# Spilling the edge codes to DRAM: one DMA per supertile on the scalar queue instead of four on the sync queue

A Trainium2 kernel in raw Bass, reviewed for correctness before it was run.

## The reference

~~~python
import numpy as np
import jax
import jax.numpy as jnp
def _softmax(x, axis=-1):
    return jax.nn.softmax(x, axis=axis)
def _gelu(x):
    return jax.nn.gelu(x, approximate=True)
def _silu(x):
    return jax.nn.silu(x)
def _sigmoid(x):
    return jax.nn.sigmoid(x)
def _layernorm(x, axis=-1, eps=1e-05):
    m = jnp.mean(x, axis=axis, keepdims=True)
    v = jnp.var(x, axis=axis, keepdims=True)
    return (x - m) / jnp.sqrt(v + eps)
def _scatter_add(tgt, idx, src, axis=0):
    return tgt.at[idx].add(src)
def _segment_sum(src, seg, n):
    return jax.ops.segment_sum(src, seg, n)
kernel_name = 'mk_adj_ffn_d1_adj_r2_529861'
def setup_inputs(seed: int=0):
    np.random.seed(seed)
    _w = jnp.asarray
    def _rec_inputs():
        import jax
        import jax.numpy as jnp
        _gk = jax.random.key(seed)
        x = -0.0005207 + 1.001 * jax.random.normal(jax.random.fold_in(_gk, 1), (4096, 128), jnp.float32)
        _a = jax.random.bernoulli(jax.random.fold_in(_gk, 2), 0.00390625, (4096, 4096))
        _a = jnp.logical_or(_a, jnp.eye(4096, dtype=bool))
        _af = _a.astype(jnp.float32)
        adj = _af
        return (x, adj)
    x, adj = _rec_inputs()
    def _L0_gnn_setup():
        import jax, jax.numpy as jnp
        import numpy as np
        N = 4096
        F = 128
        NEG_INF = -9000000000000000.0
        ALPHA = 0.2
        THRESH = 1e-06
        key = jax.random.key(seed)
        k1, k2, k3, k4 = jax.random.split(key, 4)
        x = jax.random.normal(k1, (N, F), jnp.float32)
        h0 = jax.random.normal(k2, (N, F), jnp.float32)
        limit = float(np.sqrt(6.0 / (2 * F + 1)) * 1.414)
        a = jax.random.uniform(k3, (2 * F, 1), jnp.float32, -limit, limit)
        temp = jnp.zeros((5,), jnp.float32)
        adj = jax.random.bernoulli(k4, 0.005, (N, N)).astype(jnp.float32)
        adj = jnp.maximum(adj, jnp.eye(N, dtype=jnp.float32))
        return {'x': x, 'h0': h0, 'a': a, 'temp': temp, 'adj': adj, 'l': 1}
    _L0_gnn_all = _L0_gnn_setup()
    _L0_gnn_in = {k: v for k, v in _L0_gnn_all.items() if k in ('h0', 'a', 'temp')}
    del _L0_gnn_all
    def _L0_ffn_setup():
        import jax, jax.numpy as jnp
        import numpy as np
        D_MODEL = 128
        D_STATE = 64
        D_CONV = 4
        EXPAND = 2
        HEADDIM = 64
        D_INNER = EXPAND * D_MODEL
        NHEADS = D_INNER // HEADDIM
        CONV_DIM = D_INNER + 2 * D_STATE
        D_IN_PROJ = 2 * D_INNER + 2 * D_STATE + NHEADS
        CHUNK = 128
        EPS = 1e-05
        def segsum(a):
            T = a.shape[-1]
            cs = jnp.cumsum(a, axis=-1)
            ss = cs[..., :, None] - cs[..., None, :]
            mask = jnp.tril(jnp.ones((T, T), dtype=bool))
            return jnp.where(mask, ss, -jnp.inf)
        def mamba2_block(x, W_in, conv_w, conv_b, dt_bias, A_log, D, norm_w, W_out, W_lin, b_lin):
            Bsz, L, _ = x.shape
            zxbcdt = x @ W_in
            z, xBC, dt = jnp.split(zxbcdt, [D_INNER, D_INNER + CONV_DIM], axis=-1)
            xp = jnp.pad(xBC, ((0, 0), (D_CONV - 1, 0), (0, 0)))
            conv = conv_b + sum((xp[:, k:k + L, :] * conv_w[:, k] for k in range(D_CONV)))
            xBC = jax.nn.silu(conv)
            xh, Bmat, Cmat = jnp.split(xBC, [D_INNER, D_INNER + D_STATE], axis=-1)
            dt = jax.nn.softplus(dt + dt_bias)
            A = -jnp.exp(A_log)
            nc = L // CHUNK
            xh = xh.reshape(Bsz, nc, CHUNK, NHEADS, HEADDIM)
            Bc = Bmat.reshape(Bsz, nc, CHUNK, D_STATE)
            Cc = Cmat.reshape(Bsz, nc, CHUNK, D_STATE)
            dtc = dt.reshape(Bsz, nc, CHUNK, NHEADS)
            dA = jnp.einsum('bclh,h->bhcl', dtc, A)
            A_cum = jnp.cumsum(dA, axis=-1)
            Lmat = jnp.exp(segsum(dA))
            xdt = xh * dtc[..., None]
            Y_diag = jnp.einsum('bcln,bcsn,bhcls,bcshp->bclhp', Cc, Bc, Lmat, xdt)
            decay_states = jnp.exp(A_cum[..., -1:] - A_cum)
            states = jnp.einsum('bcln,bhcl,bclhp->bchpn', Bc, decay_states, xdt)
            chunk_decay = jnp.exp(A_cum[..., -1])
            def step(h, inp):
                s, d = inp
                return (h * d[..., None, None] + s, h)
            _, prevs = jax.lax.scan(step, jnp.zeros_like(states[:, 0]), (jnp.moveaxis(states, 1, 0), jnp.moveaxis(chunk_decay, 2, 0)))
            prevs = jnp.moveaxis(prevs, 0, 1)
            Y_off = jnp.einsum('bcln,bchpn,bhcl->bclhp', Cc, prevs, jnp.exp(A_cum))
            Y = (Y_diag + Y_off + xh * D[:, None]).reshape(Bsz, L, D_INNER)
            Y = Y * jax.nn.silu(z)
            Y = Y * jax.lax.rsqrt(jnp.mean(Y * Y, axis=-1, keepdims=True) + EPS) * norm_w
            out = Y @ W_out
            return out @ W_lin + b_lin
        key = jax.random.key(seed)
        ks = jax.random.split(key, 12)
        B, L = (8, 2048)
        def gauss(k, shape, scale):
            return jax.random.normal(k, shape, dtype=jnp.float32) * scale
        return {'x': gauss(ks[0], (B, L, D_MODEL), 1.0), 'W_in': gauss(ks[1], (D_MODEL, D_IN_PROJ), D_MODEL ** (-0.5)), 'conv_w': gauss(ks[2], (CONV_DIM, D_CONV), 0.3), 'conv_b': gauss(ks[3], (CONV_DIM,), 0.1), 'dt_bias': jax.random.uniform(ks[4], (NHEADS,), minval=-4.0, maxval=-1.0), 'A_log': jnp.log(jax.random.uniform(ks[5], (NHEADS,), minval=1.0, maxval=16.0)), 'D': jnp.ones((NHEADS,), jnp.float32), 'norm_w': jnp.ones((D_INNER,), jnp.float32), 'W_out': gauss(ks[6], (D_INNER, D_MODEL), D_INNER ** (-0.5)), 'W_lin': gauss(ks[7], (D_MODEL, D_MODEL), D_MODEL ** (-0.5)), 'b_lin': jnp.zeros((D_MODEL,), jnp.float32)}
    _L0_ffn_all = _L0_ffn_setup()
    _L0_ffn_in = {k: v for k, v in _L0_ffn_all.items() if k in ('W_in', 'conv_w', 'conv_b', 'dt_bias', 'A_log', 'D', 'norm_w', 'W_out', 'W_lin', 'b_lin')}
    del _L0_ffn_all
    return {'x': x, 'adj': adj, 'L0_gnn_h0': _L0_gnn_in['h0'], 'L0_gnn_a': _L0_gnn_in['a'], 'L0_gnn_temp': _L0_gnn_in['temp'], 'L0_ffn_W_in': _L0_ffn_in['W_in'], 'L0_ffn_conv_w': _L0_ffn_in['conv_w'], 'L0_ffn_conv_b': _L0_ffn_in['conv_b'], 'L0_ffn_dt_bias': _L0_ffn_in['dt_bias'], 'L0_ffn_A_log': _L0_ffn_in['A_log'], 'L0_ffn_D': _L0_ffn_in['D'], 'L0_ffn_norm_w': _L0_ffn_in['norm_w'], 'L0_ffn_W_out': _L0_ffn_in['W_out'], 'L0_ffn_W_lin': _L0_ffn_in['W_lin'], 'L0_ffn_b_lin': _L0_ffn_in['b_lin']}
def reference(x, adj, L0_gnn_h0, L0_gnn_a, L0_gnn_temp, L0_ffn_W_in, L0_ffn_conv_w, L0_ffn_conv_b, L0_ffn_dt_bias, L0_ffn_A_log, L0_ffn_D, L0_ffn_norm_w, L0_ffn_W_out, L0_ffn_W_lin, L0_ffn_b_lin):
    import jax
    import jax.numpy as jnp
    def _L0_gnn_ref(x, h0, a, temp, adj, l):
        import jax, jax.numpy as jnp
        import numpy as np
        N = 4096
        F = 128
        NEG_INF = -9000000000000000.0
        ALPHA = 0.2
        THRESH = 1e-06
        Fdim = x.shape[1]
        feat_1 = x @ a[:Fdim]
        feat_2 = x @ a[Fdim:]
        e = jax.nn.leaky_relu(feat_1 + feat_2.T, ALPHA)
        att = jnp.where(adj > 0, e, NEG_INF)
        U = jax.nn.softmax(att, axis=1)
        P = 0.5 * U
        prop_u = U @ x
        rowsum = jnp.sum(U * P, axis=1)
        coe = jax.nn.sigmoid(temp)
        xi = x * rowsum[:, None]
        feat_odd = prop_u - xi
        feat_even = x + prop_u - xi
        feat = coe[2] * feat_odd + (1.0 - coe[2]) * feat_even
        sgn = jnp.sign(feat)
        mod = jnp.abs(feat)
        mod = jnp.where(mod > THRESH, mod - THRESH, 0.0)
        feat = mod * sgn
        pu = U @ feat
        feat_odd2 = feat - coe[3] * pu
        feat_even2 = pu + feat_odd2 * rowsum[:, None]
        feat_odd2 = coe[0] * feat_odd2 + (1.0 - coe[0]) * h0
        out = coe[1] * feat_even2 + (1.0 - coe[1]) * feat_odd2
        return out
    def _L0_ffn_ref(x, W_in, conv_w, conv_b, dt_bias, A_log, D, norm_w, W_out, W_lin, b_lin):
        import jax, jax.numpy as jnp
        import numpy as np
        D_MODEL = 128
        D_STATE = 64
        D_CONV = 4
        EXPAND = 2
        HEADDIM = 64
        D_INNER = EXPAND * D_MODEL
        NHEADS = D_INNER // HEADDIM
        CONV_DIM = D_INNER + 2 * D_STATE
        D_IN_PROJ = 2 * D_INNER + 2 * D_STATE + NHEADS
        CHUNK = 128
        EPS = 1e-05
        def segsum(a):
            T = a.shape[-1]
            cs = jnp.cumsum(a, axis=-1)
            ss = cs[..., :, None] - cs[..., None, :]
            mask = jnp.tril(jnp.ones((T, T), dtype=bool))
            return jnp.where(mask, ss, -jnp.inf)
        def mamba2_block(x, W_in, conv_w, conv_b, dt_bias, A_log, D, norm_w, W_out, W_lin, b_lin):
            Bsz, L, _ = x.shape
            zxbcdt = x @ W_in
            z, xBC, dt = jnp.split(zxbcdt, [D_INNER, D_INNER + CONV_DIM], axis=-1)
            xp = jnp.pad(xBC, ((0, 0), (D_CONV - 1, 0), (0, 0)))
            conv = conv_b + sum((xp[:, k:k + L, :] * conv_w[:, k] for k in range(D_CONV)))
            xBC = jax.nn.silu(conv)
            xh, Bmat, Cmat = jnp.split(xBC, [D_INNER, D_INNER + D_STATE], axis=-1)
            dt = jax.nn.softplus(dt + dt_bias)
            A = -jnp.exp(A_log)
            nc = L // CHUNK
            xh = xh.reshape(Bsz, nc, CHUNK, NHEADS, HEADDIM)
            Bc = Bmat.reshape(Bsz, nc, CHUNK, D_STATE)
            Cc = Cmat.reshape(Bsz, nc, CHUNK, D_STATE)
            dtc = dt.reshape(Bsz, nc, CHUNK, NHEADS)
            dA = jnp.einsum('bclh,h->bhcl', dtc, A)
            A_cum = jnp.cumsum(dA, axis=-1)
            Lmat = jnp.exp(segsum(dA))
            xdt = xh * dtc[..., None]
            Y_diag = jnp.einsum('bcln,bcsn,bhcls,bcshp->bclhp', Cc, Bc, Lmat, xdt)
            decay_states = jnp.exp(A_cum[..., -1:] - A_cum)
            states = jnp.einsum('bcln,bhcl,bclhp->bchpn', Bc, decay_states, xdt)
            chunk_decay = jnp.exp(A_cum[..., -1])
            def step(h, inp):
                s, d = inp
                return (h * d[..., None, None] + s, h)
            _, prevs = jax.lax.scan(step, jnp.zeros_like(states[:, 0]), (jnp.moveaxis(states, 1, 0), jnp.moveaxis(chunk_decay, 2, 0)))
            prevs = jnp.moveaxis(prevs, 0, 1)
            Y_off = jnp.einsum('bcln,bchpn,bhcl->bclhp', Cc, prevs, jnp.exp(A_cum))
            Y = (Y_diag + Y_off + xh * D[:, None]).reshape(Bsz, L, D_INNER)
            Y = Y * jax.nn.silu(z)
            Y = Y * jax.lax.rsqrt(jnp.mean(Y * Y, axis=-1, keepdims=True) + EPS) * norm_w
            out = Y @ W_out
            return out @ W_lin + b_lin
        return mamba2_block(x, W_in, conv_w, conv_b, dt_bias, A_log, D, norm_w, W_out, W_lin, b_lin)
    x = x + _L0_gnn_ref(_layernorm(x, axis=-1), L0_gnn_h0, L0_gnn_a, L0_gnn_temp, adj, 1)
    x = x + _L0_ffn_ref(_layernorm(x, axis=-1)[None], L0_ffn_W_in, L0_ffn_conv_w, L0_ffn_conv_b, L0_ffn_dt_bias, L0_ffn_A_log, L0_ffn_D, L0_ffn_norm_w, L0_ffn_W_out, L0_ffn_W_lin, L0_ffn_b_lin)[0]
    return x
_drawn_inputs = setup_inputs
def setup_inputs(seed=0):
    import zlib
    import numpy as np
    out = dict(_drawn_inputs(seed))
    spreads = {'L0_gnn_temp': (0.0, 0.8),
     'L0_ffn_D': (1.0, 0.2),
     'L0_ffn_norm_w': (1.0, 0.2),
     'L0_ffn_b_lin': (0.0, 0.1)}
    factors = {'L0_ffn_A_log': 7.209}
    for name, (base, spread) in spreads.items():
        noise = np.random.default_rng([zlib.crc32(name.encode()), seed]).standard_normal(out[name].shape)
        drawn = base * np.exp(spread * noise) if base else spread * noise
        out[name] = jnp.asarray(drawn.astype(out[name].dtype))
    for name, factor in factors.items():
        out[name] = (out[name] * factor).astype(out[name].dtype)
    return out
~~~

## The kernel before

This version passed the check below.

Parts that the change does not touch are left out, as marked.

~~~python
from contextlib import ExitStack
import numpy as np
import concourse.bass as bass
from concourse import mybir
F32 = mybir.dt.float32
F32R = mybir.dt.float32r
BF16 = mybir.dt.bfloat16
I8 = mybir.dt.int8
ALU = mybir.AluOpType
ACT = mybir.ActivationFunctionType
AX_X = mybir.AxisListType.X
P = 128
SHIFT = 30.0
THRESH = 1e-06
EPS = 1e-05
HUGE = 1e30
FREE = 2.0
LINK = 127.0
SLOPE = 0.2
def gnn_ffn_kernel(nc, x, adj, h0, a, temp, W_in, conv_w, conv_b, dt_bias, A_log, D, norm_w, W_out, W_lin, b_lin, out):
    N, F = x.shape
    NT = N // P
    IT = 4
    NG = NT // IT
    JB = 8
    NB = NT // JB
    BLOCKS = IT * NB
    JH = NT // BLOCKS
    XC = F + 2
    MASKS = 4
    TRB = 4
    EDGE_SLOTS = 8
    assert F == P and NG % 2 == 0
    x_v = x.rearrange("(t p) f -> p t f", p=P)
    h0_v = h0.rearrange("(t p) f -> t p f", p=P)
    out_v = out.rearrange("(t p) f -> t p f", p=P)
    xt_v = x.rearrange("(t p) f -> t p f", p=P)
    adj_v = adj.rearrange("(g i p) j -> g p i j", i=IT, p=P)
    f1_dram = nc.dram_tensor("f1_tiles", (NT, P), F32, kind="Internal").ap()
    code_dram = nc.dram_tensor("edge_codes", (NT, P, NT * P), I8, kind="Internal").ap()
    with ExitStack() as ctx:
        def sb(name, shape, dt=F32):
            return ctx.enter_context(nc.sbuf_tensor(name, shape, dt))
        def sem(name):
            return ctx.enter_context(nc.semaphore(name))
        def psum(name, shape, dt=F32):
            return ctx.enter_context(nc.psum_tensor(name, shape, dt))
        def shared(name, shape, dt, then):
            with nc.sbuf_tensor(name, shape, dt) as first:
                pass
            return first, *(sb(*t) for t in then)
        adj_in, Y2_0 = shared("adj_in", [P, 4, IT, JH * P], F32, [("Y2_0", [P, JB, 2, 2, F], F32R)])
        edges, Y2_2a = shared("edges", [P, EDGE_SLOTS, IT, P], BF16, [("Y2_2a", [P, JB, 2, F], F32R)])
        code0 = sb("code0", [P, IT, NT * P], I8)
        code1, Y2_3 = shared("code1", [P, IT, NT * P], I8, [("Y2_3", [P, JB, 2, 2, F], F32R)])
        code = [code0, code1]
        maskA = sb("maskA", [P, MASKS, JB * P], F32R)
        maskC = sb("maskC", [P, MASKS, JB * P], F32R)
        ROOM_R = 2 * 4 * P + 2 * P
# ... lines 60 to 124 left out
        DI = W_out.shape[0]
        NH = dt_bias.shape[0]
        HD = DI // NH
        DS = (conv_w.shape[0] - DI) // 2
        TAPS = conv_w.shape[1]
        CB = conv_w.shape[0] // P
        KB = DI // P
# ... lines 132 to 183 left out
        names = """x_in0 x_in1 x_in2 x_in3 small_in temp_in const_ready stats_done rstd_done norm_done norm_late dots_done xT_done xT_copied
            f1col_done sums_done negf_ready fmax_done spread_done shift_done bias_ready ycol_hi ycol_done yA_prod yA_hi yA_done yC_prod yC_hi yC_done roww_done featsum_done colw_done f1_done f1_copied f1_out f1_laid ysum_done colmean_done coef_done
            a1_ready adj_in0 adj_in1 adj_in2 adj_in3 signed tr_done coded maskA_ready maskC_ready mm_done acc_read summed
            spilled scaled_done feat_done pch vch codes_in0 codes_in1 codes_in2 codes_in3 y2_prod y2_prod_pool y2_hi y2_done
            rowx_in0 rowx_in1 base_done x1_done x1b_done stored0 stored1 w_in w_ready w_turned w_copied w_mult w_done
            ln_done rstd2 xn2_ready p_xT p_in p_cum p_g p_s p_y p_yT p_o xT_ready xl_ready in_read
# ... lines 190 to 192 left out
        S = {n: sem(n) for n in names}
        block = ctx.enter_context(nc.Block())
        R1 = NG * BLOCKS
        LEAD = 2
        SLOTS = 4
        STAGES = 5
# ... lines 199 to 213 left out
        LAST = NT - 1
# ... lines 215 to 225 left out
            return wmix_last if isinstance(c, int) and c == LAST else wmix
        def x_turned(c):
            return accC[1][:, 3 * P:4 * P] if isinstance(c, int) and c == LAST else ps[0][:, 0:P]
        def y_turned(c):
            if isinstance(c, int) and c >= NT - 4:
                return (ps[1] if c == LAST else accC[1])[:, 0:DI]
            return ps[3][:, 0:DI]
        def g_place(c):
            return accA[1][:, 0:P] if isinstance(c, int) and c >= NT - 3 else ps[1][:, 0:P]
        def out_place(c):
            if isinstance(c, int) and c >= NT - 4:
                return (ps[1] if c == LAST else accC[1])[:, DI:DI + F]
            return ps[1][:, P:P + F]
        XCH = 4
        TPC = NT // XCH
        def series(z):
            root = np.sqrt(z)
            return np.where(z > 1e-8, 2 * np.arctanh(root) / np.maximum(root, 1e-9), 2 + 2 * z / 3)
        top = 1.0 / 9.0
        points = top / 2 * (1 - np.cos(np.pi * (np.arange(64) + 0.5) / 64))
        log_c = [float(c) for c in np.polynomial.Polynomial.fit(points, series(points), 5, domain=[0, top]).convert().coef]
        def f1_bank(c):
            return accC[0] if c % 2 else accC[1]
        SPILL_AT = (5, 8, 11, 14)
        F1_AT = 13
        FIRST = [(0, 0), (0, 1), (0, 2), (1, 0), (1, 1), (0, 3), (1, 2), (1, 3)]
        Y2_AT = [[0, 1], [2, 3], [], [4, 5], [6, 7], [8, 9], [], [10, 11], [12, 13], [14, 15], [], [16, 17], [18, 19], [20, 21], [22], [23], [24, 25, 26, 27]]
        @block.sync
        def _(sp):
            def load_x(k):
                sp.dma_start(xn[:, k * TPC:(k + 1) * TPC, :], x_v[:, k * TPC:(k + 1) * TPC, :]).then_inc(S[f"x_in{k}"], 16)
            load_x(0)
            load_x(1)
            sp.dma_start(a2_row, a[F:2 * F].rearrange("f o -> o f").broadcast_to([P, F])).then_inc(S["small_in"], 16)
            sp.dma_start(a_col[:], a[0:F]).then_inc(S["small_in"], 16)
            load_x(2)
            load_x(3)
            def load_adj(G, h, wait=True):
                row = sp.snap(G) if not isinstance(G, int) else G
                if wait:
                    sp.wait_ge(S["signed"], G * BLOCKS + (h - 3))
                src = adj_v[bass.ds(row, 1), :, :, h * JH * P:(h + 1) * JH * P].rearrange("g p i j -> (g p) i j")
                sp.dma_start(adj_in[:, h % 4], src).then_inc(S[f"adj_in{h % 4}"], 16)
            def spill(G, par, it):
                row = sp.snap(G * IT + it) if not isinstance(G, int) else G * IT + it
                sp.wait_ge(S["coded"], (G + 1) * NT)
                sp.dma_start(code_dram[bass.ds(row, 1)].rearrange("i p j -> (i p) j"), code[par][:, it]).then_inc(S["spilled"], 16)
            for h in range(4):
                load_adj(0, h, wait=False)
            sp.dma_start(grow[:, 0:5], temp.rearrange("(o c) -> o c", o=1).broadcast_to([P, 5])).then_inc(S["temp_in"], 16)
            for h in range(4, BLOCKS):
                if h == F1_AT:
                    sp.wait_ge(S["f1_copied"], 8)
                    sp.dma_start(f1_dram.rearrange("(o t) i -> o (t i)", o=1), f1_rows[0:1, :]).then_inc(S["f1_out"], 16)
                if h == F1_AT + 1:
                    sp.wait_ge(S["f1_out"], 16)
                    sp.dma_start(f1_tiles, f1_dram).then_inc(S["f1_laid"], 16)
                load_adj(0, h)
            for h in range(BLOCKS):
                load_adj(1, h)
                if h in SPILL_AT:
                    spill(0, 0, SPILL_AT.index(h))
            with nc.sync.Fori(1, NG // 2) as u:
                for par in range(2):
                    for h in range(BLOCKS):
                        load_adj(u * 2 + par, h)
                        if h in SPILL_AT:
                            spill(u * 2 + (par - 1), 1 - par, SPILL_AT.index(h))
            def load_codes(T, k):
                row = sp.snap(T) if not isinstance(T, int) else T
                if not isinstance(T, int) or T >= SLOTS:
                    taken = sp.snap((T - SLOTS + 1) * NB + R1) if not isinstance(T, int) else (T - SLOTS + 1) * NB + R1 + (2 if T == SLOTS else 0)
                    sp.wait_ge(S["maskA_ready"], taken)
                    sp.wait_ge(S["maskC_ready"], taken)
                sp.dma_start(code0[:, k, :], code_dram[bass.ds(row, 1)].rearrange("i p j -> (i p) j")).then_inc(S[f"codes_in{k}"], 16)
            sp.wait_ge(S["spilled"], 16 * IT * (NG - 1))
            sp.wait_ge(S["maskA_ready"], R1 - BLOCKS)
            sp.wait_ge(S["maskC_ready"], R1 - BLOCKS)
            for T in range(SLOTS - 1):
                load_codes(T, T)
            for it in range(IT):
                spill(NG - 1, 1, it)
            sp.wait_ge(S["mm_done"], R1 - NB + 1)
            zw = DI + CB * P
            sp.dma_start(w_zdt[:, 0:DI], W_in[:, 0:DI]).then_inc(S["w_in"], 16)
            sp.dma_start(w_zdt[:, DI:DI + NH], W_in[:, zw:zw + NH]).then_inc(S["w_in"], 16)
            sp.dma_start(w_xbc, W_in[:, DI:zw]).then_inc(S["w_in"], 16)
            sp.dma_start(w_out, W_out.rearrange("(k p) n -> p k n", p=P)).then_inc(S["w_in"], 16)
            sp.dma_start(w_lin, W_lin).then_inc(S["w_in"], 16)
            sp.dma_start(conv_wt, conv_w.rearrange("(k p) n -> p k n", p=P)).then_inc(S["w_in"], 16)
            sp.dma_start(conv_bt, conv_b.rearrange("(k p) -> p k", p=P), allow_slow_non_contiguous=True).then_inc(S["w_in"], 16)
            sp.dma_start(normw, norm_w.rearrange("(k p) -> p k", p=P), allow_slow_non_contiguous=True).then_inc(S["w_in"], 16)
            for dst, src, n in ((b_row, b_lin, P), (dt_b, dt_bias, NH), (a_row, A_log, NH)):
                sp.dma_start(dst, src.rearrange("(o c) -> o c", o=1).broadcast_to([P, n])).then_inc(S["w_in"], 16)
            heads_of = D.rearrange("(k h) -> h k", h=P // HD)
            for h in range(P // HD):
                sp.dma_start(d_col[h * HD:(h + 1) * HD], heads_of[h:h + 1].broadcast_to([HD, KB]),
                             allow_slow_non_contiguous=True).then_inc(S["w_in"], 16)
            def load_rows(T, k):
                row = sp.snap(T) if not isinstance(T, int) else T
                wait(sp, "base_done", T - 1)
                sp.dma_start(x_in[:, k], xt_v[bass.ds(row, 1)].rearrange("i p j -> (i p) j")).then_inc(S[f"rowx_in{k}"], 16)
                sp.dma_start(h0_in[:, k], h0_v[bass.ds(row, 1)].rearrange("i p j -> (i p) j")).then_inc(S[f"rowx_in{k}"], 16)
            def store(T, k):
                row = sp.snap(T) if not isinstance(T, int) else T
                sp.wait_ge(S["out_done"], T + 1)
                sp.dma_start(out_v[bass.ds(row, 1)].rearrange("i p j -> (i p) j"), outb[:, k]).then_inc(S[f"stored{k}"], 16)
            sp.wait_ge(S["spilled"], 16 * IT * NG)
            sp.wait_ge(S["mm_done"], R1)
            load_rows(0, 0)
            def slot(s_, k, now, then, ok):
                if not isinstance(s_, int) or s_ + SLOTS - 1 < NT:
                    load_codes(s_ + (SLOTS - 1), (k + SLOTS - 1) % SLOTS)
                if then:
                    load_rows(s_ + 1, (k + 1) % 2)
                if ok[4]:
                    store(s_ - 5, (k - 1) % 2)
            schedule(nc.sync, slot)
            for c in range(NT - 5, NT):
                store(c, c % 2)
            sp.wait_ge(S["stored0"], 8 * NT)
            sp.wait_ge(S["stored1"], 8 * NT)
        @block.gpsimd
        def _(pool):
            g = nc.gpsimd
            chain = [0]
            def link(ins):
                chain[0] += 1
                ins.then_inc(S["pch"], 1)
                pool.wait_ge(S["pch"], chain[0])
            def step_to(ins):
# ... lines 357 to 412 left out
            def features(T, k):
                row = g.snap(T) if not isinstance(T, int) else T
                n = {q: small[:, i:i + 1] for i, q in enumerate("E e r zn rho q qa rr s".split())}
                wait(pool, "summed", T + 1)
                pool.wait_ge(S["roww_done"], 2)
                link(g.tensor_copy(small[:, 0:2], roww[:, bass.ds(row, 1), :].rearrange("p a b -> p (a b)")))
                link(g.tensor_scalar(n["qa"], acc_q[:, k, 0:1], acc_q[:, k, 1:2], n["E"], ALU.add, ALU.mult))
                link(g.tensor_tensor(num[:], ps_sum[:, k, 0], ps_sum[:, k, 1], ALU.add))
# ... lines 421 to 432 left out
                link(g.tensor_tensor(scaled[:, k], featw[:, 1], n["r"].broadcast_to([P, F]), ALU.mult))
                link(g.tensor_copy(row_out[:, bass.ds(row, 1), :].rearrange("p a b -> p (a b)"), small[:, 2:6]))
                end_chain()
                g.sem_inc(S["scaled_done"], 1)
            def feature_sum(T):
                row = g.snap(T) if not isinstance(T, int) else T
                link(g.tensor_tensor(featsum[:], featsum[:], xn[:, bass.ds(row, 2), :], ALU.add))
            link(g.memset(featsum[:], 0.0))
            pool.wait_ge(S["colmean_done"], 1)
# ... lines 442 to 470 left out
            def base_of(s_, k):
                row = g.snap(s_) if not isinstance(s_, int) else s_
                kap, wz = (row_out[:, bass.ds(row, 1), i:i + 1].rearrange("p a b -> p (a b)") for i in (3, 1))
                wait(pool, f"rowx_in{k % 2}", (s_ - k % 2) * 16 + 32)
                step_to(g.tensor_tensor(featw[:, 0], xn[:, bass.ds(row, 1), :].rearrange("p a b -> p (a b)"), kap.broadcast_to([P, F]), ALU.mult))
                link(g.tensor_tensor(featw[:, 1], h0_in[:, k % 2], coef[:, 9:10].broadcast_to([P, F]), ALU.mult))
                link(g.tensor_tensor(featw[:, 0], featw[:, 0], featw[:, 1], ALU.add))
# ... lines 478 to 553 left out
        def _(dve):
            v = nc.vector
            def statistics(k):
# ... lines 557 to 559 left out
                for t in range(k * TPC, (k + 1) * TPC):
                    dve.wait_ge(S["vch"], t + 1)
                    last = v.bn_aggr(mv[:, t, :], stats[:, t, :])
                last.then_inc(S["stats_done"], 1)
            def normalise(k):
                dve.wait_ge(S["rstd_done"], k + 1)
# ... lines 566 to 606 left out
            def turned(jt):
                words = ps[jt // JH % TRB][:, :].bitcast(I8)
                return words.rearrange("p (i r y) -> p i r y", i=IT, y=4)[:, :, :, 2 + jt % JH]
            def codes(G, par, jt):
                n = G * NT + jt
                dve.wait_ge(S["tr_done"], n + 1)
                rows = bass.ds(v.snap(G * 512) if not isinstance(G, int) else G * 512, 512)
                v.scalar_tensor_tensor(
                    out=code[par][:, :, jt * P:(jt + 1) * P], in0=f1_rows[:, rows].rearrange("p (i r) -> p i r", i=IT),
                    scalar=neg_f2[:, jt:jt + 1], in1=turned(jt),
                    op0=ALU.is_le, op1=ALU.subtract).then_inc(S["coded"], 1)
            def mask_c(n, src, b):
                wait(dve, "mm_done", n - (MASKS - 1))
                v.tensor_scalar(maskC[:, b % MASKS], src, 1.0 - LINK, None, ALU.is_equal).then_inc(S["maskC_ready"], 1)
            def mask1(G, par, b):
                if b >= BLOCKS:
                    G, par, b = G + 1, 1 - par, b - BLOCKS
                it, ch = b // NB, b % NB
                dve.wait_ge(S["coded"], G * NT + (NT if it else (ch + 1) * JB))
                mask_c(G * BLOCKS + b, code[par][:, it, ch * JB * P:(ch + 1) * JB * P], b)
            def sum1(T, k):
                row = v.snap(T) if not isinstance(T, int) else T
                w = roww[:, bass.ds(row, 1), 1:2].rearrange("p a b -> p (a b)")
                dve.wait_ge(S["acc_read"], T + 1)
                wait(dve, "scaled_done", T - 1)
                both = accC[k][:, 0:2 * XC].rearrange("p (a b) -> p a b", a=2)
                v.scalar_tensor_tensor(out=ps_sum[:, k], in0=both, scalar=w, in1=acc_s[:, k], op0=ALU.mult, op1=ALU.add).then_inc(S["summed"], 1)
            def feat1(T, k):
                row = v.snap(T) if not isinstance(T, int) else T
                mine = xn[:, bass.ds(row, 1), :].rearrange("p a b -> p (a b)")
                wait(dve, "feat_done", T)
                dve.wait_ge(S["scaled_done"], T + 1)
                inside = chain[0] > 0
                link(v.scalar_tensor_tensor(out=fwork[:, 0], in0=mine, scalar=k_one[:, k], in1=scaled[:, k], op0=ALU.mult, op1=ALU.add))
                link(v.tensor_scalar(fwork[:, 1], fwork[:, 0], -THRESH, THRESH, ALU.max, ALU.min))
                v.tensor_tensor(mine, fwork[:, 0], fwork[:, 1], ALU.subtract).then_inc(S["feat_done"], 1)
                if inside:
                    dve.wait_ge(S["feat_done"], T + 1)
                else:
                    end_chain()
            def supertile(G, par, first=False, last=False):
                for b in range(BLOCKS):
                    it, ch = b // NB, b % NB
                    if not (last and b + LEAD >= BLOCKS):
                        mask1(G, par, b + LEAD)
                    if not last:
                        if b == 0:
                            wait(dve, "maskA_ready", G * BLOCKS)
                            wait(dve, "spilled", G * IT * 16)
                        if first and b == 0:
                            dve.wait_ge(S["f1_copied"], 8)
                            dve.wait_ge(S["yC_done"], NB)
                            dve.wait_ge(S["yA_done"], NB)
                        for j in range(JH):
                            codes(G + 1, 1 - par, b * JH + j)
                    if ch == 2 and not (first and it < 1):
                        sum1(G * IT + (it - 1), (it - 1) % 2)
                    if ch == 2 and not (first and it < 2):
                        feat1(G * IT + (it - 2), it % 2)
            chain = [0]
            def step(ins):
                chain[0] += 1
                ins.then_inc(S["vch"], 1)
                return chain[0]
            def link(ins):
                dve.wait_ge(S["vch"], step(ins))
            def end_chain():
                if chain[0]:
                    dve.wait_ge(S["vch"], chain[0])
                    v.sem_clear(S["vch"])
                chain[0] = 0
            chain[0] = NT
# ... lines 679 to 682 left out
            for jt in range(NT):
# ... lines 684 to 694 left out
                if jt % JB == JB - 1:
                    y_low_a(jt // JB)
                    if jt // JB < LEAD:
                        mask1(0, 0, jt // JB)
            dve.wait_ge(S["sums_done"], 1)
            v.tensor_scalar(col_mean[:], accC[1][:, 0:F], 1.0 / N, None, ALU.mult).then_inc(S["colmean_done"], 1)
            supertile(0, 0, first=True)
            with v.Fori(0, NG // 2 - 1) as u:
                supertile(u * 2 + 1, 1)
                supertile(u * 2 + 2, 0)
# ... lines 705 to 713 left out
            G = NG - 1
            for b in range(BLOCKS):
                it, ch = b // NB, b % NB
                if b + LEAD < BLOCKS:
                    mask1(G, 1, b + LEAD)
                else:
                    mask2(b + LEAD - BLOCKS, 0, b + LEAD - BLOCKS)
                if ch == (1 if it == IT - 1 else 2):
                    sum1(G * IT + (it - 1), (it - 1) % 2)
                if ch == 2 and it < IT - 1:
                    feat1(G * IT + (it - 2), it % 2)
                for t in Y2_AT[b]:
                    y2_low(t)
# ... lines 727 to 788 left out
            def sum_parts(c, kc):
                row = v.snap(c) if not isinstance(c, int) else c
                dve.wait_ge(S["acc_read"], c + (NT + 1))
                dve.wait_ge(S["base_done"], c + 1)
                return step(v.scalar_tensor_tensor(
                    out=part, in0=accC[kc][:, 0:2 * F].rearrange("p (a b) -> p a b", a=2),
                    scalar=roww[:, bass.ds(row, 1), 1:2].rearrange("p a b -> p (a b)"), in1=acc_s[:, kc, :, 0:F], op0=ALU.mult, op1=ALU.add))
            def join_parts(summed):
                dve.wait_ge(S["vch"], summed)
# ... lines 798 to 804 left out
            def update_x1(c, kc, joined):
                row = v.snap(c) if not isinstance(c, int) else c
                dve.wait_ge(S["vch"], joined)
                wait(dve, "x1b_done", c - 1)
                v.scalar_tensor_tensor(out=x1[:, kc], in0=part[:, 0], scalar=row_out[:, bass.ds(row, 1), 0:1].rearrange("p a b -> p (a b)"), in1=base[:, kc],
                                       op0=ALU.mult, op1=ALU.add).then_inc(S["x1_done"], 1)
            def output(c, kc, kt):
# ... lines 812 to 839 left out
            def convolve(c, kc, between, y_of=None):
# ... lines 841 to 865 left out
                dve.wait_ge(S["ew_ready"], c + 1)
                last = step(v.tensor_scalar(two, e, 2.0, None, ALU.add))
                conv_step(4)
                dve.wait_ge(S["vch"], last)
                last = step(v.reciprocal(two, two))
                conv_step(5)
                dve.wait_ge(S["vch"], last)
                last = step(v.tensor_tensor(si, e, two, ALU.mult))
                conv_step(6)
                dve.wait_ge(S["vch"], last)
                last = step(v.tensor_tensor(horner[:, 0, :, 1:6], si.unsqueeze(2).broadcast_to([P, NH, 5]),
                                            si.unsqueeze(2).broadcast_to([P, NH, 5]), ALU.mult))
                conv_step(7)
                dve.wait_ge(S["vch"], last)
                last = step(v.tensor_tensor_scan(horner[:, 2].rearrange("p h c -> p (h c)"), horner[:, 0].rearrange("p h c -> p (h c)"),
                                                 horner[:, 1].rearrange("p h c -> p (h c)"), 0.0, ALU.mult, ALU.add))
                conv_step(8)
                dve.wait_ge(S["vch"], last)
                last = step(v.tensor_tensor(p, horner[:, 2, :, 5], si, ALU.mult))
                off = y_state(*y_of) if y_of is not None else None
                wait(dve, "xdt_ready", c - 1)
                wait(dve, "p_cum", c - 1)
                dve.wait_ge(S["vch"], last)
                last = step(v.scalar_tensor_tensor(out=tiny[:, 2 + kc, 0:NH], in0=tiny[:, 8, 0:NH], scalar=0.0, in1=p, op0=ALU.max, op1=ALU.add))
                if off is not None:
                    y_within(off)
                dve.wait_ge(S["vch"], last)
                v.tensor_tensor(tiny[:, 2 + kc, NH:2 * NH], tiny[:, 2 + kc, 0:NH], a_row, ALU.mult).then_inc(S["dt_ready"], 1)
            def make_gate(c, kc):
# ... lines 895 to 904 left out
            def slot(s_, k, now, then, ok):
                def mask(j):
                    if isinstance(s_, int) and (s_ == 0 and j + LEAD < NB or s_ == 1 and j < LEAD):
                        return
                    if (now if j + LEAD < NB else then):
                        mask2(s_ * NB + (j + LEAD), (k + (j + LEAD) // NB) % SLOTS, j + LEAD)
                    if isinstance(s_, int) and s_ == 0 and j == NB - 1:
                        mask2(6, 1, 2)
# ... lines 913 to 988 left out
        def _(act):
# ... lines 990 to 1018 left out
            sign(0, 2, first=True)
            turned_copy(5)
            turned_copy(6)
            sign(0, 3, first=True)
            act.wait_ge(S["bias_ready"], 1)
            s.activation(colw[:, 0, :, 0], f2col[:], ACT.Exp, bias=grow[:, 7:8])
            s.activation(colw[:, 1, :, 0], f2col[:], ACT.Exp, bias=grow[:, 5:6], scale=SLOPE).then_inc(S["colw_done"], 1)
            turned_copy(7)
            sign(0, 4)
            act.wait_ge(S["colw_done"], 2)
            s.copy(Y[:, :, :, 0, F:XC], colw[:].rearrange("p s t c -> p t s c")).then_inc(S["ycol_hi"], 1)
            def y_high_one(q, side):
                act.wait_ge(S["yC_prod" if side else "yA_prod"], q + 1)
                s.copy(Y[:, q * JB:(q + 1) * JB, side, 0, 0:F], y_first(q, side)).then_inc(S["yC_hi" if side else "yA_hi"], 1)
            def y2_high(t):
                act.wait_ge(S["feat_done" if t < NT - 2 else "last_feat"], t + 1 if t < NT - 2 else 1)
                if t == 0:
                    act.wait_ge(S["signed"], NG * BLOCKS)
                if t == JB:
                    act.wait_ge(S["coded"], NG * NT)
                if t == 2 * JB:
                    act.wait_ge(S["tr_done"], NG * NT)
                if t == 3 * JB:
                    act.wait_ge(S["spilled"], NG * IT * 16)
                if t >= 3 * JB:
                    used = R1 - BLOCKS + ((t - 3 * JB) // 2 + 1) * NB
                    act.wait_ge(S["maskA_ready"], used)
                    act.wait_ge(S["maskC_ready"], used)
                for side in range(2):
                    s.activation(y2_of(t, side)[:, 0], xn[:, t, :], ACT.Copy, scale=colw[:, side, t, 0:1]).then_inc(S["y2_hi"], 1)
            def mask_a(n, src, b):
                wait(act, "mm_done", n - (MASKS - 1))
                s.activation(maskA[:, b % MASKS], src, ACT.Relu, bias=1.0 - LINK, scale=-1.0).then_inc(S["maskA_ready"], 1)
            def mask1(G, par, b):
                if b >= BLOCKS:
                    G, par, b = G + 1, 1 - par, b - BLOCKS
                it, ch = b // NB, b % NB
                act.wait_ge(S["coded"], G * NT + (NT if it else (ch + 1) * JB))
                mask_a(G * BLOCKS + b, code[par][:, it, ch * JB * P:(ch + 1) * JB * P], b)
            def read_acc(T, k, cols, round_two=0):
                row = s.snap(T) if not isinstance(T, int) else T
                early = 2 if round_two and isinstance(T, int) and T == 0 else 0
                act.wait_ge(S["mm_done"], T * NB + (NB + early + round_two * R1))
                if round_two:
                    wait(act, "x1_done", T - 1)
                else:
                    wait(act, "scaled_done", T - 1)
                w = roww[:, bass.ds(row, 1), 0:1].rearrange("p a b -> p (a b)")
                src = accA[k][:, 0:2 * cols].rearrange("p (a b) -> p a b", a=2)
                if round_two:
                    s.mul(acc_s[:, k, :, 0:cols], src, w).then_inc(S["acc_read"], 1)
                else:
                    s.mul(acc_q[:, k], src[:, :, F + 1], w)
                    s.mul(acc_s[:, k, :, 0:F + 1], src[:, :, 0:F + 1], w).then_inc(S["acc_read"], 1)
            def supertile(G, par, first=False, last=False):
                for b in range(BLOCKS):
                    it, ch = b // NB, b % NB
                    if not last:
                        sign(G + 1, b)
                    if not (last and b + LEAD >= BLOCKS):
                        mask1(G, par, b + LEAD)
                    if ch == 1 and not (first and it == 0):
                        read_acc(G * IT + (it - 1), (it - 1) % 2, XC)
            f1_copy(1)
            f1_copy(2)
            y_high_one(0, 0)
            sign(0, 5)
            f1_copy(3)
            y_high_one(0, 1)
            f1_copy(4)
            sign(0, 6)
            f1_copy(5)
            f1_copy(6)
            sign(0, 7)
            f1_copy(7)
            y_high_one(1, 0)
            sign(0, 8)
            y_high_one(1, 1)
            mask1(0, 0, 0)
            sign(0, 9)
            act.wait_ge(S["temp_in"], 16)
            s.activation(grow[:, 0:5], grow[:, 0:5], ACT.Exp, scale=-1.0).then_inc(S["coef_done"], 1)
            sign(0, 10)
            sign(0, 11)
            y_high_one(2, 0)
# ... lines 1104 to 1116 left out
            s.activation(roww[:, :, 1], hcol[:, 1], ACT.Exp, scale=-1.0).then_inc(S["roww_done"], 1)
            supertile(0, 0, first=True)
            with s.Fori(0, NG // 2 - 1) as u:
                supertile(u * 2 + 1, 1)
                supertile(u * 2 + 2, 0)
            def mask2(n, k, j):
                b = j % NB
                if isinstance(n, int) and n < 2 * NB:
                    T, ch = FIRST[n]
                    act.wait_ge(S[f"codes_in{T}"], 16)
                    mask_a(n + R1, code0[:, T, ch * JB * P:(ch + 1) * JB * P], b)
                    return
                act.wait_ge(S[f"codes_in{k}"], code_count(n, k, b))
                mask_a(n + R1, code0[:, k, b * JB * P:(b + 1) * JB * P], b)
            G = NG - 1
            for b in range(BLOCKS):
                it, ch = b // NB, b % NB
                if b + LEAD < BLOCKS:
                    mask1(G, 1, b + LEAD)
                else:
                    mask2(b + LEAD - BLOCKS, 0, b + LEAD - BLOCKS)
                if ch == (0 if it == IT - 1 else 1):
                    read_acc(G * IT + (it - 1), (it - 1) % 2, XC)
                for t in Y2_AT[b]:
                    y2_high(t)
            mask2(2, 0, 2)
            for t in Y2_AT[BLOCKS][:-2]:
                y2_high(t)
            read_acc(NT - 1, 1, XC)
            for t in Y2_AT[BLOCKS][-2:]:
                y2_high(t)
            mask2(3, 0, 3)
            for t in range(NT - 4, NT):
                y2_high(t)
            def turn_c(c, kc):
                act.wait_ge(S["conv_ready"], c + 1)
                wait(act, "p_y", c - 1)
                s.copy(cT[0:DS, kc], xbc[DS:P, kc, CB - 1]).then_inc(S["cT_ready"], 1)
            def copy_xT(c):
                act.wait_ge(S["p_xT"], c + 1)
                wait(act, "p_in", c)
                s.copy(xn2T, x_turned(c)).then_inc(S["xT_ready"], 1)
            def read_inputs(c, kc):
                zdt, _, conv, _ = in_buffers(c)
                first, second = in_banks(c)
                own = isinstance(c, int) and c == LAST
                act.wait_ge(S["p_in"], c + 1)
# ... lines 1164 to 1209 left out
            def decayed_x(c):
# ... lines 1211 to 1213 left out
                for h in range(NH):
                    last = s.activation(xdtd[:, h * HD:(h + 1) * HD], xdt[:, h * HD:(h + 1) * HD], ACT.Copy, scale=expD[:, h, P - 1:P])
                last.then_inc(S["xdt_ready"], 1)
            def copy_yT(c):
                act.wait_ge(S["p_yT"], c + 1)
# ... lines 1219 to 1225 left out
            def slot(s_, k, now, then, ok):
                def mask(j):
                    if isinstance(s_, int) and (s_ == 0 and j + LEAD < NB or s_ == 1 and j < LEAD):
                        return
                    if (now if j + LEAD < NB else then):
                        mask2(s_ * NB + (j + LEAD), (k + (j + LEAD) // NB) % SLOTS, j + LEAD)
                    if isinstance(s_, int) and s_ == 0 and j == NB - 1:
                        mask2(6, 1, 2)
# ... lines 1234 to 1294 left out
        def _(pe):
            t_ = nc.tensor
            def turn(G, b, first=False):
                pe.wait_ge(S["signed"], G * BLOCKS + b + 1)
                if not (first and b < TRB):
                    pe.wait_ge(S["coded"], G * NT + (b - TRB + 1) * JH)
                for it in range(IT):
                    m = t_.matmul(ps[b % TRB][:, it * P:(it + 1) * P], edges[:, b % EDGE_SLOTS, it], ident2[:], start=True, stop=True)
                m.then_inc(S["tr_done"], JH)
# ... lines 1304 to 1346 left out
            def products(n, k, b, ch, cols, y=None, between=None):
# ... lines 1348 to 1366 left out
                m.then_inc(S["mm_done"], 1)
            def supertile(G, par, first=False, last=False):
                for b in range(BLOCKS):
                    it, ch = b // NB, b % NB
                    if first and b < LEAD:
                        turn(G + 1, b)
                        continue
# ... lines 1374 to 1376 left out
                    if ch == 0 and not (first and it < 2):
                        free_acc(G * IT + (it - 2))
                    products(G * BLOCKS + b, it % 2, b, ch, XC, 1 if first and it == 0 else None)
                    if not last:
                        turn(G + 1, b)
            def free_acc(T):
# ... lines 1383 to 1402 left out
            supertile(0, 0, first=True)
            with t_.Fori(0, NG // 2 - 1) as u:
                supertile(u * 2 + 1, 1)
                supertile(u * 2 + 2, 0)
            supertile(NG - 1, 1, last=True)
            def turn_weights():
                pe.wait_ge(S["w_in"], 16 * 13)
# ... lines 1410 to 1578 left out
_INS = ['x', 'adj', 'L0_gnn_h0', 'L0_gnn_a', 'L0_gnn_temp', 'L0_ffn_W_in', 'L0_ffn_conv_w', 'L0_ffn_conv_b',
        'L0_ffn_dt_bias', 'L0_ffn_A_log', 'L0_ffn_D', 'L0_ffn_norm_w', 'L0_ffn_W_out', 'L0_ffn_W_lin', 'L0_ffn_b_lin']
_OUTS = [((4096, 128), 'float32')]
def kernel(**inputs):
# ... lines 1583 to 1588 left out
    for name in _INS:
        arr = _np.ascontiguousarray(inputs[name])
        arrays[f"in_{name}_dram"] = arr
        args.append(nc.dram_tensor(f"in_{name}_dram", arr.shape, _mybir.dt.from_np(arr.dtype), kind="ExternalInput").ap())
    for i, (shape, dtype) in enumerate(_OUTS):
        dt = _mybir.dt.from_np(_np.dtype(dtype))
        args.append(nc.dram_tensor(f"out_{i}_dram", shape, dt, kind="ExternalOutput").ap())
# ... lines 1596 to 1599 left out
~~~

## The change

Round one leaves int8 edge codes in `code0` and `code1`, and each supertile's codes go to `code_dram` so that round two can reload them. The change moves that spill from the sync engine to the scalar engine and merges the four per-row-tile DMAs into one 2 MiB transfer per supertile, issued at block 2, or at block 14 in the last supertile. The sync queue is then left to the adjacency loads. All waits on `spilled` are rescaled from 64 to 16 per supertile, and the spill waits are placed so that only one spill is outstanding whenever another engine waits on that semaphore.

~~~diff
--- before.py
+++ after.py
@@ -245,9 +245,9 @@
         points = top / 2 * (1 - np.cos(np.pi * (np.arange(64) + 0.5) / 64))
         log_c = [float(c) for c in np.polynomial.Polynomial.fit(points, series(points), 5, domain=[0, top]).convert().coef]
         def f1_bank(c):
             return accC[0] if c % 2 else accC[1]
-        SPILL_AT = (5, 8, 11, 14)
+        SPILL_AT = 2
         F1_AT = 13
         FIRST = [(0, 0), (0, 1), (0, 2), (1, 0), (1, 1), (0, 3), (1, 2), (1, 3)]
         Y2_AT = [[0, 1], [2, 3], [], [4, 5], [6, 7], [8, 9], [], [10, 11], [12, 13], [14, 15], [], [16, 17], [18, 19], [20, 21], [22], [23], [24, 25, 26, 27]]
         @block.sync
@@ -265,12 +265,8 @@
                 if wait:
                     sp.wait_ge(S["signed"], G * BLOCKS + (h - 3))
                 src = adj_v[bass.ds(row, 1), :, :, h * JH * P:(h + 1) * JH * P].rearrange("g p i j -> (g p) i j")
                 sp.dma_start(adj_in[:, h % 4], src).then_inc(S[f"adj_in{h % 4}"], 16)
-            def spill(G, par, it):
-                row = sp.snap(G * IT + it) if not isinstance(G, int) else G * IT + it
-                sp.wait_ge(S["coded"], (G + 1) * NT)
-                sp.dma_start(code_dram[bass.ds(row, 1)].rearrange("i p j -> (i p) j"), code[par][:, it]).then_inc(S["spilled"], 16)
             for h in range(4):
                 load_adj(0, h, wait=False)
             sp.dma_start(grow[:, 0:5], temp.rearrange("(o c) -> o c", o=1).broadcast_to([P, 5])).then_inc(S["temp_in"], 16)
             for h in range(4, BLOCKS):
@@ -282,30 +278,24 @@
                     sp.dma_start(f1_tiles, f1_dram).then_inc(S["f1_laid"], 16)
                 load_adj(0, h)
             for h in range(BLOCKS):
                 load_adj(1, h)
-                if h in SPILL_AT:
-                    spill(0, 0, SPILL_AT.index(h))
             with nc.sync.Fori(1, NG // 2) as u:
                 for par in range(2):
                     for h in range(BLOCKS):
                         load_adj(u * 2 + par, h)
-                        if h in SPILL_AT:
-                            spill(u * 2 + (par - 1), 1 - par, SPILL_AT.index(h))
             def load_codes(T, k):
                 row = sp.snap(T) if not isinstance(T, int) else T
                 if not isinstance(T, int) or T >= SLOTS:
                     taken = sp.snap((T - SLOTS + 1) * NB + R1) if not isinstance(T, int) else (T - SLOTS + 1) * NB + R1 + (2 if T == SLOTS else 0)
                     sp.wait_ge(S["maskA_ready"], taken)
                     sp.wait_ge(S["maskC_ready"], taken)
                 sp.dma_start(code0[:, k, :], code_dram[bass.ds(row, 1)].rearrange("i p j -> (i p) j")).then_inc(S[f"codes_in{k}"], 16)
-            sp.wait_ge(S["spilled"], 16 * IT * (NG - 1))
+            sp.wait_ge(S["spilled"], 16 * (NG - 1))
             sp.wait_ge(S["maskA_ready"], R1 - BLOCKS)
             sp.wait_ge(S["maskC_ready"], R1 - BLOCKS)
             for T in range(SLOTS - 1):
                 load_codes(T, T)
-            for it in range(IT):
-                spill(NG - 1, 1, it)
             sp.wait_ge(S["mm_done"], R1 - NB + 1)
             zw = DI + CB * P
             sp.dma_start(w_zdt[:, 0:DI], W_in[:, 0:DI]).then_inc(S["w_in"], 16)
             sp.dma_start(w_zdt[:, DI:DI + NH], W_in[:, zw:zw + NH]).then_inc(S["w_in"], 16)
@@ -329,9 +319,9 @@
             def store(T, k):
                 row = sp.snap(T) if not isinstance(T, int) else T
                 sp.wait_ge(S["out_done"], T + 1)
                 sp.dma_start(out_v[bass.ds(row, 1)].rearrange("i p j -> (i p) j"), outb[:, k]).then_inc(S[f"stored{k}"], 16)
-            sp.wait_ge(S["spilled"], 16 * IT * NG)
+            sp.wait_ge(S["spilled"], 16 * NG)
             sp.wait_ge(S["mm_done"], R1)
             load_rows(0, 0)
             def slot(s_, k, now, then, ok):
                 if not isinstance(s_, int) or s_ + SLOTS - 1 < NT:
@@ -651,9 +641,9 @@
                         mask1(G, par, b + LEAD)
                     if not last:
                         if b == 0:
                             wait(dve, "maskA_ready", G * BLOCKS)
-                            wait(dve, "spilled", G * IT * 16)
+                            wait(dve, "spilled", G * 16)
                         if first and b == 0:
                             dve.wait_ge(S["f1_copied"], 8)
                             dve.wait_ge(S["yC_done"], NB)
                             dve.wait_ge(S["yA_done"], NB)
@@ -1038,9 +1028,9 @@
                     act.wait_ge(S["coded"], NG * NT)
                 if t == 2 * JB:
                     act.wait_ge(S["tr_done"], NG * NT)
                 if t == 3 * JB:
-                    act.wait_ge(S["spilled"], NG * IT * 16)
+                    act.wait_ge(S["spilled"], NG * 16)
                 if t >= 3 * JB:
                     used = R1 - BLOCKS + ((t - 3 * JB) // 2 + 1) * NB
                     act.wait_ge(S["maskA_ready"], used)
                     act.wait_ge(S["maskC_ready"], used)
@@ -1069,15 +1059,21 @@
                     s.mul(acc_s[:, k, :, 0:cols], src, w).then_inc(S["acc_read"], 1)
                 else:
                     s.mul(acc_q[:, k], src[:, :, F + 1], w)
                     s.mul(acc_s[:, k, :, 0:F + 1], src[:, :, 0:F + 1], w).then_inc(S["acc_read"], 1)
+            def spill(G, par, last):
+                row = s.snap(G * IT) if not isinstance(G, int) else G * IT
+                act.wait_ge(S["coded"], (G + 1) * NT + (0 if last else 1))
+                s.dma_start(code_dram[bass.ds(row, IT)].rearrange("i p j -> p i j"), code[par][:]).then_inc(S["spilled"], 16)
             def supertile(G, par, first=False, last=False):
                 for b in range(BLOCKS):
                     it, ch = b // NB, b % NB
                     if not last:
                         sign(G + 1, b)
                     if not (last and b + LEAD >= BLOCKS):
                         mask1(G, par, b + LEAD)
+                    if b == SPILL_AT:
+                        spill(G, par, last)
                     if ch == 1 and not (first and it == 0):
                         read_acc(G * IT + (it - 1), (it - 1) % 2, XC)
             f1_copy(1)
             f1_copy(2)
@@ -1136,8 +1132,10 @@
                 else:
                     mask2(b + LEAD - BLOCKS, 0, b + LEAD - BLOCKS)
                 if ch == (0 if it == IT - 1 else 1):
                     read_acc(G * IT + (it - 1), (it - 1) % 2, XC)
+                if b == BLOCKS - LEAD:
+                    spill(G, 1, True)
                 for t in Y2_AT[b]:
                     y2_high(t)
             mask2(2, 0, 2)
             for t in Y2_AT[BLOCKS][:-2]:
~~~

## The check

The check is the build for the chip, then a run in the instruction-level simulator with its race detector on. The run must end, and the outputs must be finite and agree with the reference within bounds. The ways it can end:

A. it passes
B. a data race: two accesses to the same memory (SBUF, PSUM or DRAM) that nothing orders, a PSUM bank conflict among them
C. a semaphore race: a wait that different increments can meet, or an increment or clear that is not ordered with a wait and can change what the wait sees
D. deadlock or hang: instructions wait on each other for ever, whether the build finds the cycle, the simulator stops, or the run times out
E. NaN or inf turns up in an output or on the way
F. wrong values: finite, but they differ from the reference by more than the check allows
G. a read of memory that was never written or still holds another tile's data, or an access out of bounds
H. the build refuses the kernel: no space, an operand or instruction that the hardware rules do not allow, or a check of the builder such as low-precision accumulation
I. the chip stops the program with an error

## The review, before the run

Sizes: NT=32, IT=4, NG=8, NB=4, BLOCKS=16, JH=2, LEAD=2, R1=128.

**Number of spills.** ACT runs `supertile(0,0)`, then a three-trip loop over G=1..6, then the inlined G=7. `b == SPILL_AT` fires once in each of G=0..6, and `b == BLOCKS - LEAD` fires once for G=7. That gives eight spills and a final count of 128. Both `16 * NG` on SP and `NG * 16` in `y2_high` equal 128.

**Buffer reuse.** `codes(G+1, 1-par)` overwrites the buffer that held G-1. DVE first waits for `spilled` at G*16, which covers spills 0..G-1. SP reloads `code0` after 16*7=112, which covers spill 6, the last one to read `code0`. It also waits for both mask counts at 112. `Y2_3` lies over `code1`; ACT waits for 128 at t=24, before its first write there.

**Reading finished codes.** The spill waits for `coded` at (G+1)*32+1, or 256 for the last, so all 32 code instructions of G have completed.

**Mixed increments on `spilled`.** This place deserves the least trust, because the Trainium skill's page "DMA: Bandwidth & Descriptors" says two DMAs in flight on one semaphore can satisfy a wait meant for the first.
- DVE's wait for G*16 precedes `codes(G+1)` tile 0. The `+ 1` makes spill G wait for that instruction, so spill G cannot contribute to DVE's wait.
- DVE has no such wait in G=7, and the last spill drops the `+ 1`. The exposed wait is SP's 112. At b=14 ACT first runs `mask2(0, 0, 0)`, which waits for `codes_in0`. SP issues that load only after its wait for 112 has passed. Spill 7 follows it in ACT's program, so it is ordered too.

**Deadlock from the `+ 1`.** At block 2 ACT waits for `codes(G+1)` tile 0.
- That needs `turn(G+1, 0)`, hence `sign(G+1, 0)`, which ACT issued at b=0.
- PE's product for block 0 uses masks made two blocks earlier. The accumulator it frees belongs to G*IT-2, which ACT read at b=13 of G-1.
- DVE needs `maskA_ready` at G*16, whose last mask was issued at b=13 of G-1, and spill G-1, issued at b=2 of G-1.
- For G=0 PE's `supertile` turns blocks 0 and 1 ahead of its own products. The visible `f1_copied` and Y work on ACT precedes the supertile.

Nothing in the chain needs ACT beyond block 2. At the end, spill 7 needs `coded` 256, already reached, and `codes_in0`, which needs spill 6 and both mask counts at 112, not spill 7.

**Ordering lost on SP.** SP no longer waits for `coded`. Adjacency slots are guarded by `signed`. The weight loads wait for `mm_done` at 125; those products need masks that themselves wait for `coded` 256, so DVE's code work is still ordered before them.

**Layout.** `code_dram[bass.ds(row, IT)].rearrange("i p j -> p i j")` is [128, 4, 4096], the shape of `code[par][:]`, and sends slot i to row G*4+i as before. The innermost run is 4096 contiguous bytes. SBUF partitions stay in dim 0. The largest dynamic row is 24, so 24+4 is within 32. Both sides are int8. The skill's DMA page lists ACT as an HWDGE issuer.

**DRAM.** Early reloads read rows 0..2 while spill 7 writes rows 28..31. Reloads of those late rows follow SP's wait for 128.

**Numerics.** The same bytes move and no arithmetic changes.

**Remaining doubt.** An omitted line might still wait on `spilled` in the old units, which would hang. Every visible wait has been rescaled, and the omitted lines are untouched by the change.

Chances: A 85%, B 4%, C 4%, D 3%, E 0.5%, F 1%, G 0.5%, H 1.5%, I 0.5%.

Forecast: A

## The result

The version passed the check. It also gave the right result on a Trainium2 chip.

## An earlier try

An earlier version of this change failed with a semaphore race:

~~~text
SemaphoreRace: Activation (I-5032) increments semaphore 152:spilled from 16 to 32 and is not ordered after DVE (I-10841)'s wait for it >= 16, which can be met by Activation (I-4857) (incremented it to 16) and also by this update: on hardware the wait may pass after either.
~~~

From that version to this one:

~~~diff
--- before.py
+++ after.py
@@ -1054,31 +1054,31 @@
                 else:
                     wait(act, "scaled_done", T - 1)
                 w = roww[:, bass.ds(row, 1), 0:1].rearrange("p a b -> p (a b)")
                 src = accA[k][:, 0:2 * cols].rearrange("p (a b) -> p a b", a=2)
                 if round_two:
                     s.mul(acc_s[:, k, :, 0:cols], src, w).then_inc(S["acc_read"], 1)
                 else:
                     s.mul(acc_q[:, k], src[:, :, F + 1], w)
                     s.mul(acc_s[:, k, :, 0:F + 1], src[:, :, 0:F + 1], w).then_inc(S["acc_read"], 1)
-            def spill(G, par):
+            def spill(G, par, last):
                 row = s.snap(G * IT) if not isinstance(G, int) else G * IT
-                act.wait_ge(S["coded"], (G + 1) * NT)
+                act.wait_ge(S["coded"], (G + 1) * NT + (0 if last else 1))
                 s.dma_start(code_dram[bass.ds(row, IT)].rearrange("i p j -> p i j"), code[par][:]).then_inc(S["spilled"], 16)
             def supertile(G, par, first=False, last=False):
                 for b in range(BLOCKS):
                     it, ch = b // NB, b % NB
                     if not last:
                         sign(G + 1, b)
                     if not (last and b + LEAD >= BLOCKS):
                         mask1(G, par, b + LEAD)
                     if b == SPILL_AT:
-                        spill(G, par)
+                        spill(G, par, last)
                     if ch == 1 and not (first and it == 0):
                         read_acc(G * IT + (it - 1), (it - 1) % 2, XC)
             f1_copy(1)
             f1_copy(2)
             y_high_one(0, 0)
             sign(0, 5)
             f1_copy(3)
             y_high_one(0, 1)
             f1_copy(4)
@@ -1127,18 +1127,20 @@
             G = NG - 1
             for b in range(BLOCKS):
                 it, ch = b // NB, b % NB
                 if b + LEAD < BLOCKS:
                     mask1(G, 1, b + LEAD)
                 else:
                     mask2(b + LEAD - BLOCKS, 0, b + LEAD - BLOCKS)
                 if ch == (0 if it == IT - 1 else 1):
                     read_acc(G * IT + (it - 1), (it - 1) % 2, XC)
+                if b == BLOCKS - LEAD:
+                    spill(G, 1, True)
                 for t in Y2_AT[b]:
                     y2_high(t)
             mask2(2, 0, 2)
             for t in Y2_AT[BLOCKS][:-2]:
                 y2_high(t)
             read_acc(NT - 1, 1, XC)
             for t in Y2_AT[BLOCKS][-2:]:
                 y2_high(t)
             mask2(3, 0, 3)
~~~

## Which parts matter

Each of these was run through the same check:

- the change without its part at lines 249 to 272 (from `SPILL_AT = (5, 8, 11, 14)`) of the kernel before: deadlocked ("DeadlockException: Deadlock detected! / simulate(): machine quiescent with 22 timeline(s) still parked — deadlock: /   core 0 I-10775: parked on SemWait { wait: SyncWait { sync_type: semaphore, id: 144, ant_name: Some("signed"), wait_mode: sem_ge_reg, wait_value: None, wait_reg: Some("SP_tmp_210") }, receive_overhead_ns: 0 }")
- the change without its part at lines 333 to 655 (from `sp.wait_ge(S["spilled"], 16 * IT * NG)`) of the kernel before: deadlocked ("DeadlockException: Deadlock detected! / simulate(): machine quiescent with 21 timeline(s) still parked — deadlock: /   core 0 I-10790: parked on SemWait { wait: SyncWait { sync_type: semaphore, id: 144, ant_name: Some("signed"), wait_mode: sem_ge_reg, wait_value: None, wait_reg: Some("SP_tmp_186") }, receive_overhead_ns: 0 }")

## Why

**One semaphore, one spill in flight.** ACT issues spills for G=0..6 at `if b == SPILL_AT:` and for G=7 at `if b == BLOCKS - LEAD:`. Each adds 16 to `spilled`, so spill G takes it from 16·G to 16·(G+1). DVE waits for G*16 at block 0 of supertile G, before it issues `codes(G + 1, ...)`.

**The `+ 1` decides it, and the earlier try shows why.** Without it, spill 1 waited only for `coded` ≥ 64. DVE reaches 64 at the end of supertile 0, before its wait at G=1. Nothing then held spill 1 behind that wait. The tool reported this pair: an increment "from 16 to 32", which is spill 1, not ordered after DVE's wait for 16.

With `(G + 1) * NT + (0 if last else 1)`, spill 1 needs `coded` ≥ 65. The 65th increment comes from tile 0 of `codes(2)`, which DVE issues after the wait has passed. The same counting holds for G=1..6. It also means that each of spills 0 to 5 has fully landed before the next one starts.

**The last spill needs another order.** DVE makes no codes after G=7, so `coded` stops at 256, and a wait for 257 could never be met (not run). The remaining intermediate wait is SP's `sp.wait_ge(S["spilled"], 16 * (NG - 1))`, for 112. ACT's `mask2(0, 0, 0)` at b=14 waits for `codes_in0`, which SP raises by a load issued after that wait. Spill 7 follows in ACT's program. Issued at block 2 of G=7, it would have lacked this order (not run).

The diff from the earlier try also adds the G=7 call. The ACT code shown there issued only spills 0..6, leaving 112 where SP and `y2_high` want 128. A hang would be expected, but the race stopped that run first (not run).

**The units must change together.** With the part holding SP's final wait and DVE's wait left out, DVE at block 0 of G=1 still asked for 64. Spill 0 had given 16. Spill 1, at block 2 of G=1 on ACT, needed `coded` 65, which DVE issues after its wait. Each waits for the other. The printed `signed` wait carries an SP register; it is SP's adjacency load, stalled because ACT signs no further block.

**The trigger must match.** With the part that sets `SPILL_AT = 2` left out, ACT compares `b` with a tuple, never equal, and SP's calls are already gone. DVE's wait at G=1 has no spill before the one in G=7. ACT cannot reach that one: at the latest, `mask1` at block 14 of G=1 asks for `coded` 72, while DVE has stopped at 64. SP again ends up parked on `signed`.

**No cycle from the `+ 1`.** Tile 0 of `codes(G + 1)` needs `sign(G + 1, 0)`, which ACT issues at block 0, ahead of its spill at block 2. The passing run confirms that the chain closes.

**Not settled.** No run isolates the rescaled wait in `y2_high`, the merged transfer's layout or the effect on speed.

## On a chip

The version also gave the right result on a Trainium2 chip, so little is left open. A right run does not itself prove the semaphore order, because the skill's DMA page says increments of two DMAs in flight can satisfy a wait meant for the first; here the code's waits keep one spill in flight, and the race detector accepted them.

## The review in hindsight

The forecast was right, and the step that decided it was "The `+ 1` makes spill G wait for that instruction, so spill G cannot contribute to DVE's wait." The earlier try confirms it: without the `+ 1`, the tool named exactly that pair, DVE's wait for 16 and the increment from 16 to 32.

The review also saw that the last spill drops the `+ 1`, and found its substitute order in `codes_in0`, from the position of `mask2(0, 0, 0)` before the spill at b=14. It checked the price of the `+ 1` by tracing what tile 0 of the next codes needs from ACT, and the passing run bears that out.

Its remaining doubt, a wait left in the old units that would hang, is the kind of failure seen when the DVE and SP rescaling was left out. No real flaw appears.

## What to carry to other kernels

When one semaphore counts a series of DMAs, show for each intermediate wait that the next DMA cannot be issued until that wait has passed, or until its issuer has waited for the DMAs that the wait counts; waiting only for the source data to be ready left the next increment unordered in the earlier try. Here spills 1 to 6 are tied behind DVE's wait by waiting for the completion count of an instruction that DVE issues after that wait; elsewhere, check that the count cannot be reached without that instruction and that the instruction does not need the DMA. Check the last trip separately, since that instruction may not exist there. When the increments per step change, rescale every wait and check that the new issue condition can fire: a wait in the old units and a stale trigger constant each deadlocked, and the printed waiter was on a different semaphore.
